# A change to a kernel

A Trainium2 kernel in raw Bass. Each change is traced through the code before it is run; then its result is given, and at the end why.

## The kernel

This version passes the check below. Parts that the changes do not touch are left out, as marked.

~~~python
from contextlib import ExitStack
import concourse.bass as bass
from concourse import mybir
P = 128
EPS = 1e-5
class Signal:
    def __init__(self, sem, per, unit=1):
        self.sem, self.per, self.unit = sem, per, unit
    def at(self, row, i=0):
        return (row * self.per + i + 1) * self.unit
    def all(self, row):
        return (row + 1) * self.per * self.unit
def build(nc, x, qkv_w, qkv_b, proj_w, proj_b, g1, b1, g2, b2, fc1_w, fc1_b, fc2_w, fc2_b,
# ... lines 14 to 16 left out
    ROWS, T, D = x.shape
    HID = fc1_w.shape[1]
    E = w_gate.shape[1]
    KD, KH, NT = D // P, HID // P, T // P
    HD, RAD = 16, 7
    HS = 4
    QB = P // HS
    NB = T // QB
    KW = 48
    G = 2
    GW = 64
# ... lines 28 to 30 left out
    LEFT = 8
    ZW = LEFT + T + 26
    NCH = 3 * KH
    HALF = 2
    NX = 2 * KH
    RING = 4
    SPLIT = 20
# ... lines 38 to 46 left out
    with ExitStack() as ctx:
        def sb(name, shape, dt=f32):
            return ctx.enter_context(nc.sbuf_tensor(name, shape, dt))
        def pair(name, shape):
            return [sb(f"{name}_hi", shape, f32r), sb(f"{name}_lo", shape, f32r)]
        def signal(name, per=1, unit=1):
            return Signal(ctx.enter_context(nc.semaphore(f"s_{name}")), per, unit)
# ... lines 54 to 65 left out
        acc = sb("acc", [P, NT, D])
# ... lines 67 to 82 left out
        ident = sb("ident", [P, P])
# ... lines 84 to 109 left out
        gates = sb("gates", [P, 2])
        b1x = sb("b1x", [P, 2, KH])
        b2x = tm[:, 0:2, :]
        b2sum = kT[:, LEFT:LEFT + D]
        psB = ctx.enter_context(nc.psum_tensor("psB", [P, 4, 512], f32))
        psA = ctx.enter_context(nc.psum_tensor("psA", [P, 4, 512], f32))
# ... lines 116 to 118 left out
        oG1 = oQK + 2 * KD
        oB1, oG2, oB2 = oG1 + KD, oG1 + 2 * KD, oG1 + 3 * KD
# ... lines 121 to 144 left out
        FIRST = 2 * KD
        NPC = len(pieces)
        def raw_piece(n):
            _, dst, inner = pieces[n]
# ... lines 149 to 153 left out
        def load_piece(eng, n):
            sem = praw[n % RING].sem
            if n == PROJ:
                for gr in range(G):
                    for s in range(HS):
                        first = (G * s + gr) * HD
                        eng.dma_start(raw_piece(n)[first:first + HD], pieces[n][0][gr, s]).then_inc(sem, 16)
            else:
                eng.dma_start(raw_piece(n), pieces[n][0]).then_inc(sem, 16)
        def loaded(n):
            return 16 * sum(G * HS if i == PROJ else 1 for i in range(n % RING, n + 1, RING))
        small_in, rows_in = signal("small_in", 8, 16), signal("rows_in", 8, 16)
        praw = [signal(f"praw{s}", 1, 16) for s in range(RING)]
        eraw = [signal(f"eraw{s}", 2 * NX // RING, 16) for s in range(RING)]
        x_first = [signal(f"x_first{i}", 1, 16) for i in range(NT)]
        xload, store = signal("xload", 1, 16), signal("store", 2, 16)
        consts, zeroed, dzero = signal("consts"), signal("zeroed", 2 + 2 * G), signal("dzero")
        small_ps, small_t = signal("small_ps"), signal("small_t")
        p_hi, p_lo, hbias_s, alpha_s = signal("p_hi"), signal("p_lo"), signal("hbias"), signal("alpha")
        up, gelu, h_hi, h_lo = signal("up"), signal("gelu"), signal("h_hi"), signal("h_lo")
# ... lines 174 to 179 stand in the diff
        vare_first, rstd_first = signal("vare_first", 2 * HALF), signal("rstd_first", 2 * HALF)
        vare, rstd = [signal(f"vare{n}", 2) for n in range(3)], [signal(f"rstd{n}", 1 if n == 0 else 2) for n in range(3)]
        tr1, t1_f0, t1_f1, t1_hi, t1_lo = signal("tr1", KD), signal("t1_f0"), signal("t1_f1"), signal("t1_hi", KD), signal("t1_lo", KD)
        qk, kT_s, qm_even, qm_odd = signal("qk", 4), signal("kT", KD), signal("qm_even", 8), signal("qm_odd", 8)
        val, vs_s, vb_in = signal("val", 2), signal("vs", 4), signal("vb_in", 12, 16)
        score, masked, smax_s, shifted = signal("score", 4), signal("masked", 8), signal("smax", 4), signal("shifted", 4)
        exped, ssum, rinv_s = signal("exped", 4), signal("ssum", 4), signal("rinv", 4)
        normed, trp, pT_s, av = signal("normed", 4), signal("trp", 8), signal("pT", 8), signal("av", 8)
        tA_hi, tA_lo, proj = signal("tA_hi", KD), signal("tA_lo", KD), signal("proj", 2)
        y_s, yb, x1 = signal("y", NT), signal("yb"), signal("x1", 2)
        tr2, t2_f0, t2_f1, t2_hi, t2_lo = signal("tr2", KD), signal("t2_f0"), signal("t2_f1"), signal("t2_hi", KD), signal("t2_lo", KD)
        sx_s, sxb, x2 = signal("sx"), signal("sxb"), signal("x2", 2)
        tr3, z3_hi, z3_lo = signal("tr3", KD), signal("z3_hi", KD), signal("z3_lo", KD)
        router, lg_s, m8_s, idx_s, tw_s, tanh_s = (signal(n) for n in ("router", "lg", "m8", "idx", "tw", "tanh"))
        gate_s, b1x_in, b2x_in, b2_s = signal("gate", 2), signal("b1x_in", 2, 16), signal("b2x_in", 2, 16), signal("b2", 2)
        def split_value(n):
            return n + 1
        def three(eng, dst, a, b, start, stop):
            for n, (u, v) in enumerate(((0, 0), (0, 1), (1, 0))):
                last = eng.matmul(dst, a[u], b[v], start=start and n == 0, stop=stop and n == 2)
            return last
# ... lines 201 to 205 left out
        def unit_scores(u):
            return pr[:, u % 2, :, :, 0:KW].rearrange("p b g k -> p (b g) k")
        HALVES = (range(0, NT // 2), range(NT // 2, NT))
        EXTRA = ((1.0, EPS), (1.0 + EPS, EPS * EPS))
        def values_bank(t, n):
            if n:
                return psA[:, 2, :] if t > 1 else psB[:, 1, :]
            return psA[:, 0 if t else 2, :]
        def proj_bank(t, h):
            return psA[:, 2 if h == 0 else 3 if t else 1, :]
        def turned_bank(t, h):
            return psA[0:PK, h, :] if t else psB[0:PK, 2 + h, :]
        def fc(t, m):
# ... lines 219 to 232 stand in the diff
                    eng.dma_start(dst.rearrange("p i n -> p (i n)"), src.rearrange("p i n -> p (i n)")).then_inc(vb_in.sem, 16)
        block = ctx.enter_context(nc.Block())
        @block.sync
        def _(sp):
            def weights(a, b):
                for n in range(a, b):
                    if n >= RING:
                        sp.wait_ge(p_lo.sem, split_value(n - RING))
                    load_piece(sp, n)
            for i in range(NT):
                sp.dma_start(xin[:, i, :], x[0, i * P:(i + 1) * P, :]).then_inc(x_first[i].sem, 16)
            rows = [(b1e.rearrange("e (c p) -> (e c) p", p=P), oE, E * KH), (b1m.rearrange("(c p) -> c p", p=P), oM, KH),
                    (fc1_b.rearrange("(c p) -> c p", p=P), oF, KH), (qkv_b.rearrange("(c p) -> c p", p=P)[0:2 * KD, :], oQK, 2 * KD),
                    (g1.rearrange("(c p) -> c p", p=P), oG1, KD), (b1.rearrange("(c p) -> c p", p=P), oB1, KD),
                    (g2.rearrange("(c p) -> c p", p=P), oG2, KD), (b2.rearrange("(c p) -> c p", p=P), oB2, KD)]
            for src, to, n in rows:
                sp.dma_start(small[to:to + n, :], src).then_inc(small_in.sem, 16)
# ... lines 250 to 252 left out
            for g in range(G):
                loads.append((bv[:, g * KD * GW:(g + 1) * KD * GW].rearrange("p (c n) -> p c n", c=KD),
                              qkv_b[2 * D:3 * D].rearrange("(o c g n) -> o c g n", o=1, c=KD, g=G)[:, :, g, :].to_broadcast([P, KD, GW])))
            loads += [(b2main[:, :], row(b2m).to_broadcast([P, D])), (wg[:, :, :], w_gate.rearrange("(k p) e -> p k e", p=P)),
                      (bg[:, :], row(b_gate).to_broadcast([P, E])), (al[:, 0:1], row(alpha).to_broadcast([P, 1]))]
            for dst, src in loads:
                sp.dma_start(dst, src).then_inc(rows_in.sem, 16)
            def chosen(f, ex):
                if f:
                    sp.wait_ge(gelu.sem, fc(f, NCH - 1) + 1)
                sp.wait_ge(tr3.sem, tr3.all(f))
                biases = smallT[:, oE:oE + E * KH].rearrange("p (e c) -> p e c", c=KH)
                for e in range(2):
                    sp.dma_start(b2x[:, e, :], b2e[bass.ds(ex[e], 1), :].to_broadcast([P, D])).then_inc(b2x_in.sem, 16)
# ... lines 267 to 273 stand in the diff
                if f >= 0:
                    sp.wait_ge(idx_s.sem, idx_s.at(f))
                    ex = [sp.value_load(idx[0:1, e:e + 1], min_val=0, max_val=E - 1) for e in range(2)]
                loads = 0
                for q, (kind, m) in enumerate(ORDER):
                    if kind == "f" and f >= 0:
                        while loads < NX and loads < m + RING + 1:
                            n, s, e, c = loads, loads % RING, loads // KH, loads % KH
                            if n == 0:
                                chosen(f, ex)
                            elif n == 1 and t < ROWS:
                                windows(sp, t)
                            if n >= RING:
                                sp.wait_ge(w_hi.sem, w_hi.at(f, n - RING))
                                sp.wait_ge(w_lo.sem, w_lo.at(f, n - RING))
                            elif f:
                                sp.wait_ge(w_hi.sem, w_hi.at(f - 1, NX - RING + n))
                                sp.wait_ge(w_lo.sem, w_lo.at(f - 1, NX - RING + n))
                            else:
                                sp.wait_ge(p_lo.sem, split_value(NPC - 1))
                            sp.dma_start(raw[:, s, 0:KD * P].rearrange("p (k n) -> p k n", k=KD),
                                         W1e[bass.ds(ex[e], 1), :, c * P:(c + 1) * P].rearrange("a (k p) n -> p (a k) n", p=P)
                                         ).then_inc(eraw[s].sem, 16)
                            sp.dma_start(raw[:, s, KD * P:],
                                         W2e[bass.ds(ex[e], 1), c * P:(c + 1) * P, :].rearrange("a p n -> p (a n)")
                                         ).then_inc(eraw[s].sem, 16)
                            loads += 1
                    if q == SPLIT and t + 1 < ROWS:
                        sp.wait_ge(sx_s.sem, sx_s.at(t))
                        sp.wait_ge(y_s.sem, y_s.all(t))
# ... lines 304 to 315 stand in the diff
            def const(ins):
                nonlocal made
                made += 1
                ins.then_inc(consts.sem, 1)
                g.wait_ge(consts.sem, made)
            const(g.memset(mhalf[:, :], -0.5))
            const(g.memset(one[:, :], 1.0))
            const(g.memset(ident[:, :], 0.0))
            const(g.affine_select(out=ident[:, :], in_=ident[:, :], compare_op=ALU.not_equal, fill=1.0, base=0,
                                  pattern=[[-1, P]], channel_multiplier=1))
            def power(row, n, adds, tiles=range(NT)):
                lo, w = tiles[0], len(tiles)
                half = 1 if tiles[-1] == NT - 1 else 0
                to = (0, 2 * NT, 3 * NT)[n] + lo
                g.wait_ge(mv_s[n].sem, mv_s[n].at(row, tiles[-1]))
# ... lines 331 to 345 left out
                elif n == 1:
                    g.wait_ge(z1_s.sem, z1_s.all(row))
# ... lines 348 to 351 left out
                g.tensor_tensor(rs[:, to:to + ww], ve[:, lo:lo + ww], mhalf[:, 0:ww], ALU.pow).then_inc(rstd[n].sem, 1)
            def roots(j, a_, b_):
                for h in range(HALF):
                    lo, hi = HALVES[h][0], HALVES[h][-1] + 1
                    g.wait_ge(mv_s[0].sem, mv_s[0].at(0, hi - 1))
                    n = (1 - j) * HALF + h
                    g.tensor_scalar(ve[:, j * NT + lo:j * NT + hi], mv[:, 0, lo:hi, 1], a_, b_, ALU.mult, ALU.add).then_inc(vare_first.sem, 1)
                    g.wait_ge(vare_first.sem, vare_first.at(0, n))
                    g.tensor_tensor(rs[:, j * NT + lo:j * NT + hi], ve[:, j * NT + lo:j * NT + hi], mhalf[:, 0:hi - lo], ALU.pow).then_inc(rstd_first.sem, 1)
            g.memset(vs[:, :, :, :].rearrange("p g i n -> p (g i n)"), 0.0).then_inc(zeroed.sem, 1)
            roots(1, *EXTRA[1])
# ... lines 363 to 365 left out
                const(g.affine_select(out=v, in_=v, compare_op=ALU.is_ge, fill=0.0, base=0, pattern=[[-HD, HS]], channel_multiplier=1))
                const(g.affine_select(out=v, in_=v, compare_op=ALU.is_ge, fill=0.0, base=HD - 1, pattern=[[HD, HS]], channel_multiplier=-1))
            const(g.memset(band[:, :], 0.0))
            for h in range(HS):
                v = band[QB * h:QB * h + QB, :]
# ... lines 371 to 377 stand in the diff
                for n in range(a, b):
                    dst = pieces[n][1]
                    g.wait_ge(p_hi.sem, split_value(n))
                    g.wait_ge(p_lo.sem, split_value(n - 1))
                    g.tensor_tensor(dst[1], raw_piece(n), dst[0].bitcast(f32), ALU.subtract).then_inc(p_lo.sem, 1)
            def split(t, n):
                f, s = t - 1, n % RING
                g.wait_ge(eraw[s].sem, eraw[s].at(f, 2 * (n // RING) + 1))
                if n >= RING:
                    g.wait_ge(down.sem, fc(t, KH + n - RING) + 1)
                elif f:
                    g.wait_ge(down.sem, fc(t - 1, NCH - RING + n) + 1)
                g.tensor_scalar(wx[0][:, s, :], raw[:, s, :], 1.0, 0.0, ALU.mult, ALU.add).then_inc(w_hi.sem, 1)
                g.wait_ge(w_hi.sem, w_hi.at(f, n))
                g.tensor_tensor(wx[1][:, s, :], raw[:, s, :], wx[0][:, s, :].bitcast(f32), ALU.subtract).then_inc(w_lo.sem, 1)
            def norm1_bias(t):
                g.wait_ge(y_s.sem, y_s.all(t))
                g.tensor_tensor(y[:, :, :], y[:, :, :], bproj[:, :].unsqueeze(1).to_broadcast([P, NT, D]), ALU.add).then_inc(yb.sem, 1)
            def shortcut(t):
                g.wait_ge(x1.sem, x1.all(t))
                g.wait_ge(t2_lo.sem, t2_lo.all(t))
                if t > 0:
                    g.wait_ge(acc_s.sem, acc_s.at(t - 1, 1))
                g.tensor_tensor(sx[:, :, :], xin[:, :, :], y[:, :, :], ALU.add).then_inc(sx_s.sem, 1)
                g.wait_ge(sx_s.sem, sx_s.at(t))
# ... lines 403 to 409 stand in the diff
                first, n = GW * gr, 2 + 2 * gr
                g.memset(vb[first:first + LEFT, 0, 0, :], 0.0).then_inc(zeroed.sem, 1)
# ... lines 412 to 417 stand in the diff
                    if t > 0 and q < NQ and ORDER[q][0] == "f" and 3 <= ORDER[q][1] < 3 + RING:
                        split(t, ORDER[q][1] - 3)
                    if t > 0 and q >= 2 and ORDER[q - 2][0] == "f" and KH <= ORDER[q - 2][1] < NCH - RING:
                        split(t, ORDER[q - 2][1] - KH + RING)
                    if t == ROWS:
                        continue
# ... lines 424 to 450 stand in the diff
            for z in zT:
                zeros += [z[:, :, 0:LEFT].bitcast(f32), z[:, :, LEFT + T:ZW].bitcast(f32)]
            for z in zeros:
                v.memset(z, 0.0).then_inc(dzero.sem, 1)
# ... lines 455 to 459 left out
            for i in range(NT):
                if i % 2 == 0:
                    v.wait_ge(rstd_first.sem, rstd_first.at(0, i * HALF // NT))
                v.tensor_scalar(tn[:, i, :], xin[:, i, :], mv[:, 0, i, 0:1], rs[:, NT + i:NT + i + 1], ALU.subtract, ALU.mult).then_inc(z1_s.sem, 1)
            def weights_low(lo, hi):
                for n in range(lo, hi):
# ... lines 466 to 472 stand in the diff
                for i in tiles:
                    if n == 1 and row:
                        v.wait_ge(mv_s[2].sem, mv_s[2].at(row - 1, i))
                    elif n == 0:
# ... lines 477 to 480 left out
                for i in tiles:
# ... lines 482 to 485 left out
            def h_low(t, kind, m, q):
                c = fc(t, m) if kind == "f" else mc(t, m)
                v.wait_ge(h_hi.sem, c + 1)
                v.tensor_tensor(hr[1][:, c % 2, :], hf[:, c % 3, :], hr[0][:, c % 2, :].bitcast(f32), ALU.subtract).then_inc(h_lo.sem, 1)
# ... lines 490 to 503 stand in the diff
                        v.wait_ge(x2.sem, x2.at(f, h))
                        if f:
                            v.wait_ge(store.sem, store.at(f - 1, h))
                    sl, old = (a[:, 2 * h:2 * h + 2, :].rearrange("p i n -> p (i n)") for a in (acc, acc if part else sx))
                    v.scalar_tensor_tensor(sl, psB[:, 2 + h, :], gates[:, part - 1:part] if part else al[:, 1:2], old, ALU.mult, ALU.add).then_inc(acc_s.sem, 1)
# ... lines 509 to 519 stand in the diff
                v.wait_ge(hi.sem, hi.at(t, c))
                v.tensor_tensor(dst[1][:, c, off:off + T], psA[:, bank, :], dst[0][:, c, off:off + T].bitcast(f32), ALU.subtract).then_inc(lo.sem, 1)
            def query_blocks(t, u):
                c, th = divmod(u, 2)
                v.wait_ge(qk.sem, qk.at(t, 2 * c + 1 if c or t else 0))
# ... lines 525 to 528 left out
                src = psA[:, 3 if c or t == 0 else 1, th * UB * QB:(th + 1) * UB * QB].rearrange("p (b q) -> p b q", q=QB)
                for s in range(HS):
                    v.tensor_scalar(qm[:, th, :, s * QB:(s + 1) * QB], src, smallT[:, oQK + c:oQK + c + 1], hmask[:, s:s + 1],
                                    ALU.add, ALU.mult).then_inc(qm_even.sem, 1)
            def values(t, n):
                v.wait_ge(val.sem, val.at(t, n))
                if t == 0 and n == 0:
                    v.wait_ge(zeroed.sem, 1)
                if t:
                    v.wait_ge(vb_in.sem, vb_in.all(t - 1))
                bank = values_bank(t, n)
                for g in range(G):
                    dst = vs[:, g, 2 * n:2 * n + 2, :].rearrange("p i (h e d) -> p i h e d", e=G, d=HD)[:, :, :, g, :]
                    src = bank.rearrange("p (i g n) -> p i g n", i=2, g=G)[:, :, g, :].rearrange("p i (h d) -> p i h d", d=HD)
                    bias = bv[:, g * KD * GW:(g + 1) * KD * GW].rearrange("p (h d) -> p h d", d=HD).unsqueeze(1).to_broadcast([P, 2, KD * HS, HD])
                    v.tensor_tensor(dst, src, bias, ALU.add).then_inc(vs_s.sem, 1)
            def mask(t, u):
                for h in range(2):
                    v.wait_ge(score.sem, score.at(t, u))
                    if u >= 2:
                        v.wait_ge(trp.sem, trp.at(t, 2 * (u - 2) + 1))
                    elif t:
                        v.wait_ge(trp.sem, trp.at(t - 1, 2 * (u + 2) + 1))
                    if u == 0:
                        v.wait_ge(tr1.sem, tr1.all(t))
                    v.scalar_tensor_tensor(
                        pr[:, u % 2, :, h, 0:KW], psA[:, h, 0:UB * KW].rearrange("p (b k) -> p b k", k=KW), HD ** -0.5,
                        band[:, :].unsqueeze(1).to_broadcast([P, UB, KW]), ALU.mult, ALU.add).then_inc(masked.sem, 1)
            def shift(t, u):
# ... lines 558 to 561 left out
                v.tensor_tensor(s, s, smax[:, th, :].unsqueeze(2).to_broadcast([P, UB * G, KW]), ALU.subtract).then_inc(shifted.sem, 1)
            def normalise(t, u):
                th, s = u % 2, unit_scores(u)
                v.wait_ge(exped.sem, exped.at(t, u))
                v.tensor_reduce(smax[:, th, :], s, AX.X, ALU.add).then_inc(ssum.sem, 1)
# ... lines 567 to 569 left out
                v.tensor_tensor(s, s, rinv[:, th, :].unsqueeze(2).to_broadcast([P, UB * G, KW]), ALU.mult).then_inc(normed.sem, 1)
            def attended_low(t, c):
                plain_low(t, c, 2 + c, tA_hi, tA_lo, zT, LEFT)
            def norm2_stats(t):
                for h in range(2):
                    sl = y[:, 2 * h:2 * h + 2, :].rearrange("p i n -> p (i n)")
                    v.wait_ge(proj.sem, proj.at(t, h))
                    v.wait_ge(yb.sem, yb.at(t))
                    v.tensor_tensor(sl, sl, proj_bank(t, h), ALU.add).then_inc(x1.sem, 1)
                    v.wait_ge(x1.sem, x1.at(t, h))
                    stats(t, 1, y, HALVES[h])
            def norm2_apply(t, h):
                v.wait_ge(rstd[1].sem, rstd[1].at(t, h))
                for i in HALVES[h]:
                    v.tensor_scalar(tm[:, i, :], y[:, i, :], mv[:, 1, i, 0:1], rs[:, 2 * NT + i:2 * NT + i + 1], ALU.subtract, ALU.mult).then_inc(z_s.sem, 1)
            def norm3_stats(t):
                for h in range(2):
                    sl = sx[:, 2 * h:2 * h + 2, :].rearrange("p i n -> p (i n)")
                    v.wait_ge((down if h else down_1).sem, mc(t, KH - 1) + 1)
                    v.wait_ge(sxb.sem, sxb.at(t))
                    v.tensor_tensor(sl, sl, psA[:, 2 + h, :], ALU.add).then_inc(x2.sem, 1)
                    v.wait_ge(x2.sem, x2.at(t, h))
                    stats(t, 2, sx, HALVES[h])
            def norm3_apply(t):
                v.wait_ge(tr2.sem, tr2.all(t))
                for i in range(NT):
                    if i % 2 == 0:
                        v.wait_ge(rstd[2].sem, rstd[2].at(t, i * 2 // NT))
                    v.tensor_scalar(tm[:, i, :], sx[:, i, :], mv[:, 2, i, 0:1], rs[:, 3 * NT + i:3 * NT + i + 1], ALU.subtract, ALU.mult).then_inc(z_s.sem, 1)
# ... lines 599 to 601 left out
            def shifts(row):
                v.wait_ge(*((rstd[0].sem, rstd[0].at(row - 1)) if row else (rstd_first.sem, rstd_first.all(0))))
                if row:
                    v.wait_ge(y_s.sem, y_s.all(row - 1))
                v.scalar_tensor_tensor(nb[:, :], mv[:, 0, :, 0], -1.0, rs[:, 0:NT], ALU.mult, ALU.mult).then_inc(nb_s.sem, 1)
            def norm1_z(row):
                v.wait_ge(rstd[0].sem, rstd[0].at(row - 1))
                v.wait_ge(trp.sem, trp.all(row - 1))
                for i in range(NT):
                    v.tensor_scalar(tn[:, i, :], xin[:, i, :], mv[:, 0, i, 0:1], rs[:, NT + i:NT + i + 1], ALU.subtract, ALU.mult).then_inc(z1_s.sem, 1)
            def choose(t):
                v.wait_ge(router.sem, router.at(t))
                v.scalar_tensor_tensor(lg[:, :], (psA[:, 1, 0:E] if t else psB[:, 2, 0:E]), 1.0 / T, bg[:, :], ALU.mult, ALU.add).then_inc(lg_s.sem, 1)
# ... lines 615 to 621 left out
            def route_gates(f):
                v.wait_ge(tanh_s.sem, tanh_s.at(f))
                if f:
                    v.wait_ge(acc_s.sem, acc_s.all(f - 1))
                for k in range(2):
                    v.tensor_scalar(gates[:, k:k + 1], tw[:, 1:2], al[:, 2 + k:3 + k], al[:, 2:3], ALU.mult, ALU.add).then_inc(gate_s.sem, 1)
            def route_bias(f):
# ... lines 629 to 631 left out
                    v.wait_ge(score.sem, score.all(f + 1))
                v.scalar_tensor_tensor(b2sum, b2x[:, 0, :], gates[:, 0:1], b2main[:, :], ALU.mult, ALU.add).then_inc(b2_s.sem, 1)
                v.wait_ge(b2_s.sem, b2_s.at(f, 0))
                v.scalar_tensor_tensor(b2sum, b2x[:, 1, :], gates[:, 1:2], b2sum, ALU.mult, ALU.add).then_inc(b2_s.sem, 1)
            def add_bias(f):
# ... lines 637 to 643 stand in the diff
            for c in range(KD):
                v.tensor_scalar(hbias[:, c, :], hmask[:, :], smallT[:, oQK + c:oQK + c + 1], None, ALU.mult).then_inc(hbias_s.sem, 1)
# ... lines 646 to 652 stand in the diff
                for k in range(2):
                    v.tensor_scalar(al[:, 2 + k:3 + k], al[:, 1:2], k - 0.5, 0.5 - k, ALU.mult, ALU.add).then_inc(alpha_s.sem, 1)
                v.tensor_scalar(b2main[:, :], b2main[:, :], al[:, 1:2], None, ALU.mult).then_inc(alpha_s.sem, 1)
                v.wait_ge(alpha_s.sem, 4)
            for t in range(ROWS + 1):
                f = t - 1
                for q in range(NQ + 2):
                    if q >= 2 and there(ORDER[q - 2][0], t) and ORDER[q - 2][0] == "f" and ORDER[q - 2][1] % KH == KH - 1:
                        gather(t, ORDER[q - 2][1])
                    if t < ROWS:
                        if q == 3:
                            normalise(t, 0)
                        elif q == 9:
# ... lines 666 to 678 stand in the diff
                            if t > 1:
                                values(t, 1)
# ... lines 681 to 688 stand in the diff
                        else:
                            normalise(t, 1)
                    elif q == 4 and t > 0 and t < ROWS:
                        normalise(t, 1)
                    elif q == 5 and t < ROWS:
                        mask(t, 2)
                        shift(t, 2)
                    elif q == 7 and t < ROWS:
                        mask(t, 3)
# ... lines 698 to 738 left out
        def _(a):
# ... lines 740 to 752 left out
            def hidden(t, kind, m):
                c = fc(t, m) if kind == "f" else mc(t, m)
                if kind == "m":
                    src, func, bias = psA[:, m % 2, :], ACT.Gelu, smallT[:, oF + m:oF + m + 1]
                else:
                    src, func = psB[:, m % 2, :], ACT.Gelu_apprx_tanh
                    bias = smallT[:, oM + m:oM + m + 1] if m < KH else b1x[:, (m - KH) // KH, m % KH:m % KH + 1]
# ... lines 760 to 764 left out
                a.activation(hf[:, c % 3, :], src, func, bias=bias).then_inc(gelu.sem, 1)
                a.wait_ge(gelu.sem, c + 1)
                if c >= 2:
                    a.wait_ge(down.sem, c - 1)
                a.activation(hr[0][:, c % 2, :], hf[:, c % 3, :], ACT.Copy).then_inc(h_hi.sem, 1)
            def gained_T(t, tr, f0, f1, hi, bank, gain, bias):
                a.wait_ge(tr.sem, tr.at(t, 0))
                a.activation(zf[0], psA[:, bank, :], ACT.Identity, bias=smallT[:, bias:bias + 1], scale=smallT[:, gain:gain + 1]).then_inc(f0.sem, 1)
                for c in range(KD):
                    a.wait_ge((f1 if c else f0).sem, (f1 if c else f0).at(t))
                    a.activation(zT[0][:, c, LEFT:LEFT + T], zf[c], ACT.Copy).then_inc(hi.sem, 1)
            def keys(t, c):
# ... lines 777 to 784 left out
                a.activation(kT[:, LEFT:LEFT + T], psA[:, 2 if c else 0, :], ACT.Identity, bias=smallT[:, oQK + j:oQK + j + 1]).then_inc(kT_s.sem, 1)
# ... lines 786 to 796 left out
            def norm1_y(t):
# ... lines 798 to 800 left out
                for i in range(NT):
                    a.activation(y[:, i, :], xin[:, i, :], ACT.Identity, bias=nb[:, i:i + 1], scale=rs[:, i:i + 1]).then_inc(y_s.sem, 1)
# ... lines 803 to 813 left out
            def turned(t, u):
                for h in range(2):
# ... lines 816 to 818 left out
                    else:
                        a.wait_ge(t1_lo.sem, t1_lo.all(t))
                    a.activation(pT[0:PK, 4 * h:4 * h + 4, :].rearrange("p b q -> p (b q)"), turned_bank(t, h), ACT.Copy).then_inc(pT_s.sem, 1)
            def attended_high(t, c):
# ... lines 823 to 825 left out
                    a.wait_ge(val.sem, val.all(t))
                a.activation(zT[0][:, c, LEFT:LEFT + T], psA[:, 2 + c, :], ACT.Copy).then_inc(tA_hi.sem, 1)
            gained_T(0, tr1, t1_f0, t1_f1, t1_hi, 0, oG1, oB1)
            weights_high(FIRST - 1, FIRST)
            keys(0, 0)
# ... lines 831 to 836 stand in the diff
                    if q < NQ and there(ORDER[q][0], t):
                        hidden(t, *ORDER[q])
                    if q == 0 and f >= 0:
                        a.wait_ge(tw_s.sem, tw_s.at(f))
                        a.activation(tw[:, 1:2], tw[:, 0:1], ACT.Tanh, scale=0.5).then_inc(tanh_s.sem, 1)
                    if t == ROWS:
                        continue
# ... lines 844 to 888 left out
                    elif q == SPLIT + 8 and t + 1 < ROWS:
                        a.wait_ge(t2_lo.sem, t2_lo.all(t))
                        a.wait_ge(up.sem, mc(t, KH - 1) + 1)
# ... lines 892 to 901 left out
                    elif q == NQ:
                        if t:
                            a.wait_ge(up.sem, fc(t, NCH - 1) + 1)
                            a.wait_ge(router.sem, router.at(t - 1))
                        for c in range(KD):
                            a.wait_ge(tr3.sem, tr3.at(t, c))
                            a.activation(z3[0][:, c, :], psA[:, 2 + c, :], ACT.Identity, accum_out=msum[:, c:c + 1]).then_inc(z3_hi.sem, 1)
# ... lines 909 to 911 left out
        def _(pe):
            def transposes(tr, c, src, bank):
                for i in range(NT):
                    last = pe.transpose(psA[:, bank, i * P:(i + 1) * P], src[:, i, c * P:(c + 1) * P], ident[:, :])
                last.then_inc(tr.sem, 1)
            def chunk_up(t, kind, m):
                if kind == "m":
                    ps, z, off = psA, zT, LEFT
# ... lines 920 to 922 left out
                else:
                    ps, z, off = psB, z3, 0
                    w1, _ = chunk_weights(m)
                    if m == 0:
                        pe.wait_ge(z3_lo.sem, z3_lo.all(t - 1))
                    if m >= KH:
                        pe.wait_ge(w_lo.sem, w_lo.at(t - 1, m - KH))
                    if m >= 2:
                        pe.wait_ge(gelu.sem, fc(t, m - 2) + 1)
                    elif t > 1:
                        pe.wait_ge(gelu.sem, fc(t - 1, NCH - 2 + m) + 1)
                    elif m == 1:
                        pe.wait_ge(vs_s.sem, vs_s.all(1))
                for k in range(KD):
                    if kind == "m" and m == 0:
                        pe.wait_ge(t2_lo.sem, t2_lo.at(t, k))
                    last = three(pe, ps[:, m % 2, :], w1[k], [a[:, k, off:off + T] for a in z], k == 0, k == KD - 1)
                last.then_inc(up.sem, 1)
            def chunk_down(t, kind, m):
                if kind == "m":
                    c, ps, w2, j = mc(t, m), psA, [w[:, m, :] for w in wf2], m
                    if t == 0 and m % 2 == 0:
                        pe.wait_ge(p_lo.sem, split_value(SECOND + m // 2))
                else:
                    c, ps, w2, j = fc(t, m), psB, chunk_weights(m)[1], m % KH
                    if t == 1 and m < KH and m % 2 == 0:
# ... lines 949 to 955 stand in the diff
                        pe.wait_ge(x1.sem, x1.at(t, h))
                    elif j == 0 and m:
                        pe.wait_ge(acc_s.sem, acc_s.at(t - 1, 2 * (m // KH - 1) + h))
                    elif j == 0 and t > 1:
# ... lines 960 to 966 stand in the diff
                for k in range(KD):
                    if c == 0:
                        pe.wait_ge(t1_lo.sem, t1_lo.at(t, k))
                    last = three(pe, psA[:, bank, :], [w[:, k, col:col + P] for w in wqkv], [z[:, k, LEFT:LEFT + T] for z in zT], k == 0, k == KD - 1)
                last.then_inc(qk.sem, 1)
            def values(t, n, parts=range(2)):
                bank = values_bank(t, n)
                for j in parts:
                    to = LEFT + (2 * n + j) * P
                    for k in range(KD):
                        last = three(pe, bank[:, j * D:(j + 1) * D].rearrange("p (g c n) -> p g c n", g=G, c=KD), [z[:, k, to:to + P] for z in zT],
                                     [w[:, k, 2 * D:].rearrange("p (c g n) -> p g c n", c=KD, g=G) for w in wqkv], k == 0, k == KD - 1)
# ... lines 979 to 1034 left out
            def project(t, parts):
                for h in range(2):
                    for j in range(2):
                        i = 2 * h + j
                        for k in parts:
                            last = three(pe, proj_bank(t, h)[:, j * D:(j + 1) * D], [z[:, k, LEFT + i * P:LEFT + (i + 1) * P] for z in zT],
# ... lines 1041 to 1043 left out
            def route(t):
                pe.wait_ge(z3_hi.sem, z3_hi.all(t))
                for k in range(KD):
                    last = pe.matmul(psA[:, 1, 0:E] if t else psB[:, 2, 0:E], msum[:, k:k + 1].to_broadcast([P, P]), wg[:, k, :], start=k == 0, stop=k == KD - 1)
                last.then_inc(router.sem, 1)
            def next_norm(row):
                pe.wait_ge(z1_s.sem, z1_s.all(row))
                for c in range(KD):
                    pe.wait_ge(gelu.sem, mc(row - 1, KH - 2 + c) + 1)
                    transposes(tr1, c, tn, c)
# ... lines 1054 to 1061 stand in the diff
                    for i in HALVES[h]:
                        last = pe.transpose(psA[:, c, i * P:(i + 1) * P], tn[:, i, c * P:(c + 1) * P], ident[:, :])
                    if h:
                        last.then_inc(tr1.sem, 1)
# ... lines 1066 to 1072 stand in the diff
            pe.wait_ge(p_lo.sem, split_value(3))
            project_qk(0, 0, 1, 0)
            pe.wait_ge(rows_in.sem, rows_in.all(0))
            values(0, 0)
            for t in range(ROWS + 1):
                f = t - 1
                for q in range(NQ + 2):
                    if q < NQ and there(ORDER[q][0], t):
                        chunk_up(t, *ORDER[q])
                    if q == SPLIT + 8 and t == 0:
# ... lines 1083 to 1165 left out
                    elif q == NQ + 1:
# ... lines 1167 to 1170 left out
                        elif t:
                            pe.wait_ge(gelu.sem, mc(t, KH - 1) + 1)
# ... lines 1173 to 1197 left out
~~~

## The check

Each version is built for the chip and then run in the instruction-level simulator with its race detector on. The run must end, and the outputs must be finite and agree with the reference within bounds. A version can fail by a data race, a semaphore race, a deadlock, NaN or inf, wrong values, a read of memory that it has not written, or a refusal by the build. The simulator fills memory that was never written with NaN and refuses most reads of bytes that still belong to an earlier tile.

## Change 1, to the kernel above

~~~diff
--- before.py
+++ after.py
@@ -174,6 +174,7 @@
         down_1, down = signal("down_1"), signal("down")
         w_hi, w_lo = signal("w_hi", NX), signal("w_lo", NX)
         acc_s, acc_b = signal("acc", 6), signal("acc_b")
+        last_b, last_down, last_acc, last_store = signal("last_b", 2), signal("last_down"), signal("last_acc"), signal("last_store", 1, 16)
         nb_s = signal("nb")
         z1_s, z_s = signal("z1", NT), signal("z", 2 * NT)
         st_s, mv_s = [signal(f"st{n}", NT) for n in range(3)], [signal(f"mv{n}", NT) for n in range(3)]
@@ -219,14 +220,14 @@
             return CHUNK["f", t - 1, m]
         def mc(t, m):
             return CHUNK["m", t, m]
-        def windows(eng, t):
+        WINDOWS = ((0, 0, P - LEFT, LEFT, range(1, NT), 1), (0, LEFT, 0, KW - LEFT, range(NT), 0),
+                   (1, 0, QB - LEFT, KW, range(NT), 0), (2, 0, 2 * QB - LEFT, KW, range(NT), 0),
+                   (3, 0, 3 * QB - LEFT, QB + LEFT, range(NT), 0), (3, QB + LEFT, 0, KW - QB - LEFT, range(0, NT - 1), -1))
+        def windows(eng, t, some=WINDOWS):
             eng.wait_ge(vs_s.sem, vs_s.all(t))
             if t:
                 eng.wait_ge(av.sem, av.all(t - 1))
-            for s, key, at, n, tiles, back in (
-                    (0, 0, P - LEFT, LEFT, range(1, NT), 1), (0, LEFT, 0, KW - LEFT, range(NT), 0),
-                    (1, 0, QB - LEFT, KW, range(NT), 0), (2, 0, 2 * QB - LEFT, KW, range(NT), 0),
-                    (3, 0, 3 * QB - LEFT, QB + LEFT, range(NT), 0), (3, QB + LEFT, 0, KW - QB - LEFT, range(0, NT - 1), -1)):
+            for s, key, at, n, tiles, back in some:
                 for gr in range(G):
                     dst = vb[GW * gr + key:GW * gr + key + n, s, tiles[0]:tiles[-1] + 1, :]
                     src = vs[at:at + n, gr, tiles[0] - back:tiles[-1] + 1 - back, :]
@@ -267,7 +268,7 @@
                     sp.dma_start(b1x[:, e, :], biases[:, bass.ds(ex[e], 1), :].rearrange("p a c -> p (a c)")).then_inc(b1x_in.sem, 16)
             weights(FIRST, 2 * RING)
             sp.wait_ge(zeroed.sem, zeroed.all(0))
-            windows(sp, 0)
+            windows(sp, 0, WINDOWS[:4])
             weights(2 * RING, 17)
             for t in range(ROWS + 1):
                 f = t - 1
@@ -304,12 +305,22 @@
                         sp.dma_start(xin[:, :, :], x[t + 1, :, :].rearrange("(i p) n -> p i n", p=P)).then_inc(xload.sem, 16)
                         if t == 0:
                             weights(17, NPC)
-                if f >= 0:
+                if t == ROWS:
+                    def tokens(a, b):
+                        return out[f, a * P:b * P, :].rearrange("(i p) n -> p i n", p=P)
+                    sp.wait_ge(acc_s.sem, acc_s.at(f, 4))
+                    sp.dma_start(tokens(0, 2), acc[:, 0:2, :]).then_inc(store.sem, 16)
+                    sp.wait_ge(last_acc.sem, last_acc.at(0))
+                    sp.dma_start(tokens(2, 3), acc[:, 2:3, :]).then_inc(last_store.sem, 16)
+                    sp.wait_ge(acc_s.sem, acc_s.at(f, 5))
+                    sp.dma_start(tokens(3, 4), acc[:, 3:4, :]).then_inc(store.sem, 16)
+                elif f >= 0:
                     for h in range(2):
                         sp.wait_ge(acc_s.sem, acc_s.at(f, 4 + h))
                         sp.dma_start(out[f, h * T // 2:(h + 1) * T // 2, :].rearrange("(i p) n -> p i n", p=P),
                                      acc[:, 2 * h:2 * h + 2, :]).then_inc(store.sem, 16)
             sp.wait_ge(store.sem, store.all(ROWS - 1))
+            sp.wait_ge(last_store.sem, last_store.at(0))
         @block.gpsimd
         def _(g):
             made = 0
@@ -371,7 +382,6 @@
                 const(g.affine_select(out=v, in_=v, compare_op=ALU.is_ge, fill=-1e30, base=RAD - LEFT, pattern=[[1, KW]], channel_multiplier=-1))
                 const(g.affine_select(out=v, in_=v, compare_op=ALU.is_ge, fill=-1e30, base=LEFT + RAD, pattern=[[-1, KW]], channel_multiplier=1))
             assert made == N_CONST, made
-            roots(0, *EXTRA[0])
             g.wait_ge(dzero.sem, 7)
             g.wait_ge(rows_in.sem, rows_in.all(0))
             def weights(a, b):
@@ -403,7 +413,7 @@
                 if t == 0:
                     g.wait_ge(h_lo.sem, mc(0, 0) + 1)
                 g.tensor_tensor(sx[:, :, :], sx[:, :, :], bfc2[:, :].unsqueeze(1).to_broadcast([P, NT, D]), ALU.add).then_inc(sxb.sem, 1)
-            g.wait_ge(rstd_first.sem, rstd_first.all(0))
+            g.wait_ge(rstd_first.sem, rstd_first.at(0, HALF - 1))
             g.memset(vb[HP:GW, :, :, :].rearrange("p s i n -> p (s i n)"), 0.0).then_inc(zeroed.sem, 1)
             g.wait_ge(zeroed.sem, 2)
             for gr in range(G):
@@ -412,6 +422,7 @@
                 g.wait_ge(zeroed.sem, n + 1)
                 g.memset(vb[first:first + KW, HS - 1, NT - 1, :], 0.0).then_inc(zeroed.sem, 1)
                 g.wait_ge(zeroed.sem, n + 2)
+            roots(0, *EXTRA[0])
             weights(4, 8)
             for t in range(ROWS + 1):
                 for q in range(NQ + 2):
@@ -424,27 +435,28 @@
                     if q == 2 and t == 0:
                         g.wait_ge(normed.sem, normed.at(0, 3))
                         norm1_bias(0)
-                        weights(8, 13)
+                        weights(8, 12)
                     elif q == 7 and t:
                         norm1_bias(t)
                     elif q == 14:
                         for h in range(2):
                             power(t, 1, EXTRA[:1], HALVES[h])
+                        if t == 0:
+                            weights(12, 13)
                     elif q == SPLIT - 1:
                         shortcut(t)
                         if t == 0:
                             weights(13, 17)
                     elif q == SPLIT + 4 and t + 1 < ROWS:
+                        if t == 0:
+                            weights(17, 18)
                         power(t + 1, 0, EXTRA)
-                    elif q == SPLIT + 5 and t == 0:
-                        g.wait_ge(z1_s.sem, z1_s.all(1))
-                        weights(17, 19)
                     elif q == SPLIT + 9:
                         for h in range(2):
                             power(t, 2, EXTRA[:1], HALVES[h])
                     elif q == NQ and t == 0:
                         g.wait_ge(z_s.sem, z_s.all(0))
-                        weights(19, NPC)
+                        weights(18, NPC)
         @block.vector
         def _(v):
             zeros = [kT[:, 0:LEFT], kT[:, LEFT + T:ZW], pr[:, 1, :, :, KW:].rearrange("p b g k -> p (b g) k")]
@@ -466,7 +478,7 @@
                     dst = pieces[n][1]
                     v.wait_ge(p_hi.sem, split_value(n))
                     v.tensor_tensor(dst[1], raw_piece(n), dst[0].bitcast(f32), ALU.subtract).then_inc(p_lo.sem, 1)
-            weights_low(0, FIRST - 1)
+            weights_low(0, FIRST - 2)
             v.wait_ge(small_ps.sem, 1)
             v.tensor_copy(smallT[:, :], psA[:, 3, 0:NSM]).then_inc(small_t.sem, 1)
             def stats(row, n, src, tiles=range(NT)):
@@ -490,14 +502,25 @@
             def gather(t, m):
                 f, part = t - 1, m // KH
                 for h in range(2):
+                    if h and t == ROWS and part == 2:
+                        v.wait_ge(acc_s.sem, acc_s.at(f, 3))
+                        for i, sem in ((2, last_down), (3, down)):
+                            v.wait_ge(sem.sem, sem.at(0) if i == 2 else fc(t, m) + 1)
+                            v.scalar_tensor_tensor(acc[:, i, :], (psB if i == 2 else psA)[:, 3, 0:D], gates[:, 1:2], acc[:, i, :], ALU.mult, ALU.add
+                                                   ).then_inc((last_acc if i == 2 else acc_s).sem, 1)
+                        continue
                     if h:
                         v.wait_ge(down.sem, fc(t, m) + 1)
                     else:
                         v.wait_ge(down_1.sem, fc(t, m) + 1)
                     if part == 1 and h == 0:
                         v.wait_ge(gate_s.sem, gate_s.all(f))
-                    if part == 2:
+                    if part == 1 and t == ROWS:
+                        v.wait_ge(last_b.sem, last_b.at(0, h))
+                    elif part == 2 and t < ROWS:
                         v.wait_ge(acc_b.sem, acc_b.at(f))
+                    elif part == 2:
+                        v.wait_ge(acc_s.sem, acc_s.at(f, 2 + h))
                     elif part:
                         v.wait_ge(acc_s.sem, acc_s.at(f, h))
                     else:
@@ -509,11 +532,13 @@
             def gained_low(hi, lo, c, gained):
                 v.wait_ge(hi.sem, hi.at(gained, c))
                 v.tensor_tensor(zT[1][:, c, LEFT:LEFT + T], zf[c], zT[0][:, c, LEFT:LEFT + T].bitcast(f32), ALU.subtract).then_inc(lo.sem, 1)
-            def gained_T(t, tr, f1, hi, lo, bank, gain, bias):
+            def gained_second(t, tr, f1, bank, gain, bias):
                 v.wait_ge(tr.sem, tr.at(t, 1))
                 if t == 0:
                     v.wait_ge(small_t.sem, 1)
                 v.tensor_scalar(zf[1], psA[:, bank, :], smallT[:, gain + 1:gain + 2], smallT[:, bias + 1:bias + 2], ALU.mult, ALU.add).then_inc(f1.sem, 1)
+            def gained_T(t, tr, f1, hi, lo, bank, gain, bias):
+                gained_second(t, tr, f1, bank, gain, bias)
                 for c in range(KD):
                     gained_low(hi, lo, c, t)
             def plain_low(t, c, bank, hi, lo, dst, off):
@@ -637,7 +662,15 @@
                 v.wait_ge(b2_s.sem, b2_s.all(f))
                 v.wait_ge(acc_s.sem, acc_s.at(f, 3))
                 v.tensor_tensor(acc[:, :, :], acc[:, :, :], b2sum.unsqueeze(1).to_broadcast([P, NT, D]), ALU.add).then_inc(acc_b.sem, 1)
-            gained_T(0, tr1, t1_f1, t1_hi, t1_lo, 1, oG1, oB1)
+            def add_bias_half(f, h):
+                sl = acc[:, 2 * h:2 * h + 2, :]
+                v.wait_ge(b2_s.sem, b2_s.all(f))
+                v.wait_ge(acc_s.sem, acc_s.at(f, h))
+                v.tensor_tensor(sl, sl, b2sum.unsqueeze(1).to_broadcast([P, 2, D]), ALU.add).then_inc(last_b.sem, 1)
+            gained_second(0, tr1, t1_f1, 1, oG1, oB1)
+            weights_low(FIRST - 2, FIRST - 1)
+            for c in range(KD):
+                gained_low(t1_hi, t1_lo, c, 0)
             weights_low(FIRST - 1, FIRST)
             v.wait_ge(consts.sem, N_CONST)
             v.wait_ge(small_t.sem, 1)
@@ -646,7 +679,6 @@
             query_blocks(0, 0)
             v.wait_ge(rows_in.sem, rows_in.all(0))
             values(0, 0)
-            shifts(0)
             def alphas():
                 v.tensor_scalar(al[:, 1:2], al[:, 0:1], 0.1, 1.0, ALU.max, ALU.min).then_inc(alpha_s.sem, 1)
                 v.wait_ge(alpha_s.sem, 1)
@@ -666,13 +698,16 @@
                             normalise(t, 3)
                         elif q == 15:
                             norm2_apply(t, 1)
+                    if q == 0 and t == 1:
+                        mask(t, 0)
                     if q < NQ and there(ORDER[q][0], t):
                         h_low(t, *ORDER[q], q)
                     if q == 0:
                         if f >= 0:
                             route_gates(f)
                         if t < ROWS:
-                            mask(t, 0)
+                            if t != 1:
+                                mask(t, 0)
                             if t == 0:
                                 values(t, 1)
                             shift(t, 0)
@@ -681,8 +716,12 @@
                     elif q == 1 and t < ROWS:
                         mask(t, 1)
                         shift(t, 1)
-                    elif q == 18 and f >= 0:
+                        if t == 0:
+                            shifts(t)
+                    elif q == 18 and 0 <= f < ROWS - 1:
                         add_bias(f)
+                    elif t == ROWS and q in (13, 14):
+                        add_bias_half(f, q - 13)
                     elif q == 3 and t < ROWS:
                         if t:
                             query_blocks(t, 2)
@@ -831,6 +870,8 @@
             a.wait_ge(hbias_s.sem, KD)
             query_blocks(0, 1)
             weights_high(4, 8)
+            a.wait_ge(zeroed.sem, zeroed.all(0))
+            windows(a, 0, WINDOWS[4:])
             for t in range(ROWS + 1):
                 f = t - 1
                 for q in range(NQ + 2):
@@ -949,7 +990,10 @@
                         pe.wait_ge(p_lo.sem, split_value(NPC - KH // 2 + m // 2))
                 def tokens(i):
                     a = [h[:, c % 2, i * P:(i + 1) * P] for h in hr]
-                    return three(pe, ps[:, 2 + i // 2, (i % 2) * D:(i % 2 + 1) * D], a, w2, j == 0 and i % 2 == 0, j == KH - 1 and i % 2 == 1)
+                    if t == ROWS and m >= 2 * KH and i == NT - 1:
+                        return three(pe, psA[:, 3, 0:D], a, w2, j == 0, j == KH - 1)
+                    return three(pe, ps[:, 2 + i // 2, (i % 2) * D:(i % 2 + 1) * D], a, w2, j == 0 and i % 2 == 0,
+                                 j == KH - 1 and (i % 2 == 1 or t == ROWS and m >= 2 * KH and i == NT - 2))
                 pe.wait_ge(h_lo.sem, c + 1)
                 for h in range(2):
                     if j == 0 and kind == "m":
@@ -960,7 +1004,9 @@
                         pe.wait_ge(acc_s.sem, acc_s.at(t - 2, 4 + h))
                     elif j == 0:
                         pe.wait_ge(lg_s.sem, lg_s.at(0))
-                    tokens(2 * h)
+                    first = tokens(2 * h)
+                    if h and t == ROWS and m == NCH - 1:
+                        first.then_inc(last_down.sem, 1)
                     tokens(2 * h + 1).then_inc((down if h else down_1).sem, 1)
             def project_qk(t, c, which, bank):
                 col = which * D + c * P
@@ -1054,8 +1100,10 @@
             def warm(n):
                 for _ in range(n):
                     pe.matmul(psB[:, 0, :], wqkv[0][:, 0, 0:P], wqkv[0][:, 0, 0:T], start=True, stop=True)
-            WARM = {3: 9, 4: 5, 5: 4, 7: 5, 8: 6, 10: 4, 11: 4, 12: 1, 14: 12, 16: 8, 31: 1}
+            WARM = {3: 9, 4: 5, 5: 4, 7: 4, 8: 13, 10: 4, 11: 3, 14: 16, 16: 8, 31: 1}
             pe.wait_ge(consts.sem, 4)
+            for _ in range(9):
+                pe.matmul(psB[:, 0, 0:P], ident[:, :], ident[:, :], start=True, stop=True)
             for h in range(2):
                 pe.wait_ge(z1_s.sem, z1_s.at(0, 2 * h + 1))
                 for c in range(KD):
@@ -1066,7 +1114,7 @@
             pe.wait_ge(small_in.sem, small_in.all(0))
             pe.transpose(psA[:, 3, 0:NSM], small[:, :], ident[0:NSM, 0:NSM]).then_inc(small_ps.sem, 1)
             pe.wait_ge(p_hi.sem, split_value(1))
-            warm(5)
+            warm(10)
             pe.wait_ge(p_lo.sem, split_value(2))
             pe.wait_ge(small_t.sem, 1)
             project_qk(0, 0, 0, 3)
~~~

### Trace

1. Hunks in order.
- 174: new semaphores `last_b`, `last_down`, `last_acc`, `last_store`.
- 219: `WINDOWS` hoisted; `windows` takes a subset (`vb`, `vs`, `vb_in`).
- 267: SP issues only `WINDOWS[:4]` for row 0.
- 304: last row stored as three DMAs of `acc` (`store`, `last_store`).
- 371, 403, 412: GpSimd `roots(0)` moves behind the `vb` memsets; the `rstd_first` wait drops from 4 to 2.
- 424: GpSimd `weights` ranges recut; a `z1_s.all(1)` wait removed (`p_lo`).
- 466, 509, 637: DVE `weights_low(FIRST-2)` moves between `gained_second` and `gained_low`; new `add_bias_half`.
- 490: `gather` gets last-row branches (`psB[:,3]`, `psA[:,3]`, `acc`).
- 646, 666, 681: `shifts(0)` moves to q=1; `mask(1,0)` moves before `h_low`; last-row bias added at q=13,14.
- 831: ACT issues `WINDOWS[4:]`.
- 949, 960: PE sends token tile 3 of the last expert to `psA[:,3,0:D]`; `last_down`.
- 1054, 1066: warm-up counts; nine `ident` matmuls into `psB[:,0,0:P]`.

2. Shapes. `psA[:, bank, :]` is 512 wide and meets `[.., off:off+T]`, so T=512, NT=4. Two D-wide tiles fill a bank, so D=256, KD=2, FIRST=4. `CHUNK`, `ORDER` and the value of `KH` are not printed. `q == SPLIT + 9` and the WARM key 31 need NQ near 30; NQ = 4·KH fits KH=8, NCH=24, taken as an inference.

3. Roots. `roots(1)` has n=0,1 and leaves `rstd_first`=2; `at(0, HALF-1)`=2 is met by it. `roots(0)` has n=2,3, bringing it to 4. DVE's first `tn` writes wait 1 and 2 and read `rs[:, NT+i]`, from `roots(1)`. Is `rs[:, 0:NT]` read early? `shifts(0)` waits `rstd_first.all(0)`=4. ACT's `norm1_y` waits (798 to 800) are left out. `ve` columns 0:4 versus 4:8 are disjoint. `roots(0)` now follows `dzero`, `rows_in` and memsets, none of which needs `rs`. No cycle arises here.

4. Row-0 windows on two queues. 4·2 + 2·2 = 12 DMAs of 16 = 192 = `vb_in.all(0)`. ACT waits `zeroed.all(0)`=6 (one `vs` memset, one `vb` memset, two per group), then `vs_s.all(0)`=4. Destinations: s=3 keys 0:40 and 40:48 from ACT, s=0,1,2 from SP, all disjoint. Can ACT's stall on `vs_s`=4 close a cycle? DVE reaches `values(0,1)` at t=0, q=0 after `mask(0,0)`, which waits `score.at(0,0)` and `tr1`. ACT has already issued `keys(0,0)` and `query_blocks(0,1)`. PE's score and `values(0,1)` placement (979 to 1034, 1083 to 1165) and the `vb_in` reader's wait are left out. The printed DVE waits name no ACT signal issued after the new lines.

5. `p_lo` order. DVE: pieces 0,1, then `smallT` copy, `tn` writes earlier, `gained_second`, piece 2, `gained_low`, piece 3. Increments stay 1,2,3,4. PE waits `p_lo`≥3 before `project_qk(0,0,0,3)`, after its `tr1` transposes and `small_ps`, which is all `gained_second` needs (`tr1`=2, `small_t`=1). Piece 2 waits `p_hi`≥3 from ACT ahead of its `gained_T(0)`. The chain is acyclic.

6. GpSimd recut: 8..11, 12, 13..16, 17, 18..NPC−1, ascending with no gap. Piece 12 now comes at q=14 of t=0, after `power(0,1)`, which needs `proj`. If the projection weights were piece 12 that would be a cycle; `PROJ` and `SECOND` are not printed. The nearest printed consumer is `chunk_down` waiting `SECOND + m // 2`, whose first trip also waits `x1.at(0,h)`, so fc2 pieces are needed only after norm2 statistics. Piece 17 is loaded by SP after `sx_s.at(0)`, produced at q=19, before GpSimd's q=24. Piece 18 at q=NQ precedes PE's t=1 wait `NPC - KH//2 + m//2`. The dropped `z1_s.all(1)` wait guarded no operand of `weights`: those are `raw_piece(n)` and `dst`, covered by `p_hi` and `p_lo`.

7. Last row on DVE, t=ROWS, f=ROWS−1, base B=6f. Part 0: `acc_s`=B+1, B+2. q=13,14: `add_bias_half` waits `b2_s.all(f)` and B+1+h; `last_b`=1,2. Part 1 takes the `last_b.at(0,h)` branch; `acc_s`=B+3, B+4. Part 2, h=0 waits `at(f,2)`=B+3, gives B+5. h=1 waits `at(f,3)`=B+4; i=2 increments `last_acc`, i=3 gives B+6 = `all(f)`. The count matches per=6. For t<ROWS, part 2 still waits `acc_b`, part 1 `acc_s.at(f,h)`; `add_bias` runs for f≤ROWS−2, matching waits at t≤ROWS−1.

8. Does q=13 lie between gather part 0 and part 1? Gather part 0 runs at position(f,7)+2, part 1 at position(f,15)+2. The old `add_bias` at q=18 needs part 1 by q≤18, so position(f,15)≤16; f chunks in sequence from q=0 give at least 15. So part 1 runs at q=17 or 18 and part 0 at q=9 or 10. Both halves at 13,14 fall between. `route_bias` must come before q=13 on DVE; its call lies in lines 698 to 738, left out. At t=ROWS, q=13 no earlier branch of the elif chain catches it.

9. New PSUM use, `psA[:,3,0:D]` at t=ROWS, m=16..23. Earlier users: `tr3` of row ROWS−1, read by ACT before `z3_hi` and by the low pass before `z3_lo`; PE waits `z3_lo.all(t-1)` at m=0. `norm3_stats` read bank 3 before `tr3` overwrote it. No "m" chunk or attention runs at t=ROWS. Tile 3 gets `start` at j=0, its own group; tile 2 in `psB[:,3,0:D]` has `start` at j=0 (i%2=0) and `stop` at j=7. One group per bank. The j=0 wait `acc_s.at(t-1, 2+h)` still frees `psB[:,3]`.

10. Collision at m=23? DVE reads `psB[:,3,0:D]` after `last_down`=1, attached to tile 2's last matmul. PE then writes only `psA` bank 3, a different bank. The Trainium skill, PSUM — Partial Sum Buffer, states matmuls complete in program order and collisions are per bank. DVE reads `psA[:,3,0:D]` after `down`=fc+1, on tile 3's last matmul. Each DVE instruction has one PSUM input.

11. Stores. `acc[:,0:2]` after B+5, `acc[:,2:3]` after `last_acc`=1, `acc[:,3:4]` after B+6. `store` gets two increments in this row, so `store.all(ROWS-1)` is the exact total; `last_store`=16 is waited. No partial `store` wait for the last row exists. Numerically, `b2sum` is added once, earlier; only rounding order moves.

12. Moved `mask(1,0)`: same DVE-side `masked` order; it waits `score.at(1,0)`, formerly preceded by `h_low` at q=0. A cycle needs PE's scores behind `chunk_down` of chunk 0, which waits `h_lo`; PE's printed q=0 work is `chunk_up`, needing no `h_lo`. `shifts(0)` at q=1 delays `nb_s`, then `y_s`, first needed by `norm1_bias(0)` behind `normed.at(0,3)`; ACT's call site is left out.

13. Warm matmuls: `ident` is ready at `consts`≥4; fp32 128×128 operands in SBUF, output 128 columns of `psB` bank 0, later overwritten by `warm` and `chunk_up` with `start`, all on PE. No reader sees it.

14. No printed line yields a fault. The remaining exposure is a deadlock through unprinted placement (steps 4, 6, 8). The riskiest new access is DVE's read of `psB[:,3,0:D]` while PE still works, closed by `first.then_inc(last_down.sem, 1)` with tile 3 moved to `psA[:,3,0:D]`. The version should pass.

Verdict before the run: it passes the check (chance of passing: 77 in 100).

### Result

The version passed the check. It also gave the right result on a Trainium2 chip.

## Why change 1 passed

A near version failed with a data race:

~~~text
PsumBankConflict: PSUM bank conflict (core 0): DVE READ(psB) and the earlier PE WRITE(psB) both use PSUM bank 3, partitions 0-31, and nothing orders them: the earlier instruction is PE instruction #15479 and engine DVE is only synchronized with PE instructions through #15476.
Prior Instruction I-33360 :  PE Matmult out=[dt.float32@psB_set+1792:[[2048, 128], [1, 256]]] in=[dt.float32r@wx_hi_set+1792:[[2048, 128], [1, 256]], dt.float32r@hr_lo_set+896:[[1024, 128], [1, 128]]] start_tensor_calc=False stop_tensor_calc=True tile_size=(128, 128) tile_position=(0, 0)  update:S[s_down]++1
[cut]
~~~

From that version to this one:

~~~diff
--- before.py
+++ after.py
@@ -507,5 +507,5 @@
                         for i, sem in ((2, last_down), (3, down)):
                             v.wait_ge(sem.sem, sem.at(0) if i == 2 else fc(t, m) + 1)
-                            v.scalar_tensor_tensor(acc[:, i, :], psB[:, 3, (i - 2) * D:(i - 1) * D], gates[:, 1:2], acc[:, i, :], ALU.mult, ALU.add
+                            v.scalar_tensor_tensor(acc[:, i, :], (psB if i == 2 else psA)[:, 3, 0:D], gates[:, 1:2], acc[:, i, :], ALU.mult, ALU.add
                                                    ).then_inc((last_acc if i == 2 else acc_s).sem, 1)
                         continue
@@ -991,5 +991,8 @@
                 def tokens(i):
                     a = [h[:, c % 2, i * P:(i + 1) * P] for h in hr]
-                    return three(pe, ps[:, 2 + i // 2, (i % 2) * D:(i % 2 + 1) * D], a, w2, j == 0 and i % 2 == 0, j == KH - 1 and i % 2 == 1)
+                    if t == ROWS and m >= 2 * KH and i == NT - 1:
+                        return three(pe, psA[:, 3, 0:D], a, w2, j == 0, j == KH - 1)
+                    return three(pe, ps[:, 2 + i // 2, (i % 2) * D:(i % 2 + 1) * D], a, w2, j == 0 and i % 2 == 0,
+                                 j == KH - 1 and (i % 2 == 1 or t == ROWS and m >= 2 * KH and i == NT - 2))
                 pe.wait_ge(h_lo.sem, c + 1)
                 for h in range(2):
~~~

The tightest place is the last row's early read of token tile 2. DVE's last wait on PE before that read is `last_down`, raised by tile 2's last matmul, while PE still has tile 3's three matmuls to run. The deciding rule is in the Trainium skill, PSUM — Partial Sum Buffer: two engines in one bank and quadrant collide even on disjoint columns.

The near version kept tile 3 in `psB` bank 3. The message's write at `psB_set+1792` is 3·512 + 256, the upper 256 columns of that bank. Its operand `hr_lo_set+896` is 512 + 3·128, tile 3. It updates `s_down`, and #15479 lies three instructions past #15476, one call of `three`. The message is cut before it prints the read, but #15476 is then tile 2's last matmul, which raises `last_down`, and the only DVE read between the waits on `last_down` and `down` is the `i == 2` read of columns 0:256.

Here `three(pe, psA[:, 3, 0:D], a, w2, j == 0, j == KH - 1)` moves tile 3 to another bank, and `(psB if i == 2 else psA)[:, 3, 0:D]` reads it there after `down`. Tile 3 has its own `start` at `j == 0`. In earlier rows, and in parts 0 and 1 of the last row, both tiles still share the bank, protected by `v.wait_ge(down.sem, fc(t, m) + 1)`, which follows both. No chip run of the near version is shown (not run).

The trace in hindsight. Step 10 decided it: DVE's read of `psB[:,3,0:D]` after `last_down` is safe because PE's remaining writes go to `psA` bank 3, and step 9 cleared that bank's earlier users. Several rested on left-out lines or inference: KH=8 (steps 2, 8), `norm1_y`'s waits (3), PE's score placement (4, 12), ACT splitting piece 2 before `gained_T` (5), `PROJ`, `SECOND` and the piece destinations (6), the `route_bias` call (8), the `z3_lo` pass (9). The completed, race-free run settles the deadlock doubts of steps 4, 6, 8 and 12 and the dropped `z1_s.all(1)` wait for this schedule.

To carry over. When a change adds an earlier semaphore so that DVE evacuates one part of a PSUM tile sooner, list the matmuls issued after the one that signals and check that none of those not ordered behind DVE's read writes the same bank and quadrant, whatever its columns.
